# A change to a kernel

A Trainium2 kernel in raw Bass. Each change is traced through the code before it is run; then its result is given, and at the end why.

## The inputs

From the reference program:

~~~python
kernel_name = 'mk_adaln_d1_jaxref_r2_8eb56f'
_drawn_inputs = setup_inputs
def setup_inputs(seed: int=0):
    np.random.seed(seed)
    _w = jnp.asarray
    def _L0_attn_setup():
        import jax, jax.numpy as jnp
        import numpy as np
        DIM = 512
        EPS = 1e-12
        def _rmsnorm(x, gamma):
            norm = jnp.sqrt(jnp.sum(x * x, axis=-1, keepdims=True))
            scale = jnp.asarray(np.sqrt(x.shape[-1]), x.dtype)
            return x / jnp.maximum(norm, EPS) * scale * gamma
        key = jax.random.key(seed)
        k1, k2, k3 = jax.random.split(key, 3)
        b, n, d = (2, 2048, DIM)
        x = jax.random.normal(k1, (b, n, d), dtype=jnp.float32)
        w_qkva = jax.random.normal(k2, (3 * d, d), dtype=jnp.float32) * (1.0 / np.sqrt(d))
        gamma = jnp.ones((d,), dtype=jnp.float32)
        return {'x': x, 'gamma': gamma, 'w_qkva': w_qkva}
    _L0_attn_in = _L0_attn_setup()
    def _L0_ffn_setup():
        import jax, jax.numpy as jnp
        import numpy as np
        K = 2
        CAP_FACTOR = 1.25
        key = jax.random.key(seed)
        ks = jax.random.split(key, 6)
        B, T, C, H, E = (8, 1024, 512, 2048, 8)
        return {'x': jax.random.normal(ks[0], (B, T, C), dtype=jnp.float32), 'Wr': jax.random.normal(ks[1], (C, E), dtype=jnp.float32) * 0.02, 'W1': jax.random.normal(ks[2], (E, C, H), dtype=jnp.float32) * 0.02, 'b1': jax.random.normal(ks[3], (E, H), dtype=jnp.float32) * 0.02, 'W2': jax.random.normal(ks[4], (E, H, C), dtype=jnp.float32) * 0.02, 'b2': jax.random.normal(ks[5], (E, C), dtype=jnp.float32) * 0.02}
    _L0_ffn_in = _L0_ffn_setup()
    _L0_c = _w((lambda *s: np.random.randn(*s).astype(np.float32) * 0.05)(4, 512))
    _L0_wmod = _w((lambda *s: np.random.randn(*s).astype(np.float32) * 0.05)(512, 6 * 512) * 512 ** (-0.5))
    _d = {'L0_attn_x': _L0_attn_in['x'], 'L0_attn_gamma': _L0_attn_in['gamma'], 'L0_attn_w_qkva': _L0_attn_in['w_qkva'], 'L0_ffn_Wr': _L0_ffn_in['Wr'], 'L0_ffn_W1': _L0_ffn_in['W1'], 'L0_ffn_b1': _L0_ffn_in['b1'], 'L0_ffn_W2': _L0_ffn_in['W2'], 'L0_ffn_b2': _L0_ffn_in['b2'], 'L0_c': _L0_c, 'L0_wmod': _L0_wmod}
    _x0 = _d['L0_attn_x']
    _d['L0_attn_x'] = jax.random.normal(jax.random.fold_in(jax.random.key(seed), 1), (4, 2048, 512), dtype=_x0.dtype)
    del _x0
    return _d
def setup_inputs(seed=0):
    import zlib
    import numpy as np
    out = dict(_drawn_inputs(seed))
    spreads = {'L0_attn_gamma': (1.0, 0.2)}
    factors = {'L0_ffn_Wr': 4.154,
     'L0_ffn_W1': 4.39,
     'L0_ffn_b1': 8.0,
     'L0_ffn_W2': 3.63,
     'L0_ffn_b2': 26.619}
    for name, (base, spread) in spreads.items():
        noise = np.random.default_rng([zlib.crc32(name.encode()), seed]).standard_normal(out[name].shape)
        drawn = base * np.exp(spread * noise) if base else spread * noise
        out[name] = jnp.asarray(drawn.astype(out[name].dtype))
    for name, factor in factors.items():
        out[name] = (out[name] * factor).astype(out[name].dtype)
    return out
~~~

## The kernel

This version passes the check below. Parts that the changes do not touch are left out, as marked.

~~~python
from contextlib import ExitStack
import concourse.bass as bass
from concourse import mybir
ALU = mybir.AluOpType
ACT = mybir.ActivationFunctionType
AX = mybir.AxisListType.X
F32 = mybir.dt.float32
F16 = mybir.dt.float16
I32 = mybir.dt.int32
ABSMAX = bass.bass_isa.ReduceOp.absmax
P = 128
B, T, D = 4, 2048, 512
TOKENS = B * T
KC = D // P
E = 8
H = 2048
HC = H // P
CAP = int(T / E * 1.25)
SLOTS = B * CAP
NSLOTS = E * SLOTS
BLK = 512
TB = BLK // P
NB = TOKENS // BLK
BPB = T // BLK
UNIT = 2 * CAP
UT = UNIT // P
ROW = 2 * D + 8
META = D
KEXP = 4
HID_SHIFT = 2.0 ** -9
B1_SHIFT = 2.0 ** -18
# ... lines 32 to 39 stand in the diff
MOD_BANK = {0: 6, 1: 5, 2: 2, 3: 3, 4: 4, 5: 1}
MOD_DONE = {1: 1, 0: 2, 2: 5, 3: 6, 4: 7, 5: 8}
ROW_DONE = {0: 3, 1: 4, 2: 5, 3: 6, 4: 7, 5: 8}
WQ_LINKS = 12
WLINKS = 20
W2_MAX = (14, 16, 18, 20)
W2_SCALE = 21
W2_HI = (24, 26, 28, 30)
W2_LO = (25, 27, 29, 31)
NP = HC // 2
PERIOD = 7
SLOT_P1, SLOT_P2, SLOT_P6, SLOT_P5, SLOT_P7, SLOT_P4, SLOT_P3 = 0, 3, 4, 6, 8, 12, 16
SLOT_R0, SLOT_R1, SLOT_H11, SLOT_R2, SLOT_H22, SLOT_Q21, SLOT_H21, SLOT_H12 = 1, 5, 5, 9, 11, 13, 14, 18
SLOT_C11, SLOT_L11, SLOT_C22, SLOT_L22, SLOT_L21, SLOT_C12, SLOT_L12 = 4, 6, 10, 12, 15, 17, 20
NSLOT = PERIOD * (NP - 1) + SLOT_L12 + 1
NLINK = 12
PLAIN = 2
W2_NEXT = 6
EXPONENT = 0x7F800000
def build_program(nc, x, gamma, wq, wr, w1, b1, w2, b2, ct, wmod, out):
    xf = x.rearrange("b t d -> (b t) d")
    rows = nc.dram_tensor("slot_rows", [NSLOTS, ROW // 2], I32, kind="Internal").ap()
    mod_rows = nc.dram_tensor("mod_rows", [B, MODW], F32, kind="Internal").ap()
    with ExitStack() as ctx:
        def sb(name, shape, dt):
            return ctx.enter_context(nc.sbuf_tensor(name, shape, dt))
# ... lines 66 to 98 left out
        h2T = part(8 * BLK // 2).bitcast(F16).rearrange("p (c n) -> p c n", c=8)
# ... lines 100 to 103 left out
        silcb = h2T.rearrange("p c n -> p (c n)").bitcast(F32)[:, 0:KC * P].rearrange("p (c n) -> p c n", c=KC)
# ... lines 105 to 130 left out
        def scn_of(n):
            return scn_late if n >= NB - 2 else scn
        def sig_of(n):
            return sig_late if n == NB - 1 else sig
# ... lines 135 to 142 left out
        upper = sb("upper", [P, P], F16)
        ones = sb("ones", [P, P], F16)
# ... lines 145 to 152 left out
        wrs = sb("wrs", [P, 2, KC, E], F16)
# ... lines 154 to 164 left out
        mxr = sb("mxr", [P, 1], F32)
        maxd = sb("maxd", [P, 3], F32)
        ones32 = sb("ones32", [P, P], F32)
        mg0 = sb("mg0", [P, 4], F32)
        ex0 = sb("ex0", [P, 4], F32)
        sc0 = sb("sc0", [P, 4], F32)
        is0 = sb("is0", [P, 4], F32)
        iq = sb("iq", [P, 2], F32)
        mrow = sb("mrow", [P, 4], F32)
        half = sb("half", [P, TB], F32)
        eps = sb("eps", [P, TB], F32)
        sum1 = sb("sum1", [P, TB], F32)
        nm1 = sb("nm1", [P, 2, TB], F32)
        vs1 = sb("vs1", [P, TB], F32)
        rs1 = sb("rs1", [P, TB], F32)
        ss1 = sb("ss1", [P, TB], F32)
        rn1 = sb("rn1", [P, TB], F32)
        sum2 = sb("sum2", [P, TB], F32)
        nm2 = sb("nm2", [P, 2, TB], F32)
        vs2 = sb("vs2", [P, TB], F32)
# ... lines 185 to 190 stand in the diff
        eqt = sb("eqt", [P, TB, E], F32)
        wgt = sb("wgt", [P, TB, E], F32)
        oh = sb("oh", [P, 2, TB, E], F32)
        wsl = sb("wsl", [P, 2, TB, E], F32)
        mh = sb("mh", [P, TB, E], F16)
        cm = sb("cm", [P, E], F16)
        cb = sb("cb", [P, E], F16)
        cs = sb("cs", [P, E], F32)
        rv = sb("rv", [P, 6, TB], F32)
        ex2 = sb("ex2", [P, TB], F32)
        pv = sb("pv", [P, 2, TB], F32)
        pmx = sb("pmx", [1, 1], F32)
        pmy = sb("pmy", [P, 2], F32)
        slf = sb("slf", [P, 2, TB], F32)
        sli = sb("sli", [P, 2, 2, TB], I32)
        idi = sb("idi", [P, TB], I32)
        idf = sb("idf", [P, TB], F32)
        ecur = sb("ecur", [P, 1], F32)
        meta = sb("meta", [P, 2, UT, 3], F32)
        midx = sb("midx", [P, 2, UT], I32)
# ... lines 211 to 219 left out
        bank = [ctx.enter_context(nc.psum_tensor(f"bank{i}", [P, 512], F32)) for i in range(8)]
        bank_a, bank_kv, bank_q, bank_t, bank_r = bank[0], bank[1:3], bank[3:5], bank[5:7], bank[7]
        def turn_bank(n, t):
            return (bank[5], bank[6], bank[4], bank[7])[t] if n == NB - 1 else bank_t[t % 2]
# ... lines 224 to 267 left out
        s_xn = sem("s_xn")
# ... lines 269 to 286 left out
        s_ex = sem("s_ex")
        s_rt = sem("s_rt")
# ... lines 289 to 297 left out
        s_wlo = sem("s_wlo")
# ... lines 299 to 348 left out
        def wait(eng, s, value):
            if isinstance(value, int) and value <= 0:
                return
            eng.wait_ge(s, value)
# ... lines 353 to 355 left out
        def attn_steps(step):
            for i in range(NB):
                step(i // 4, i % 4, i)
        def has(i, off):
            return 0 <= i + off < NB
        def rel(q, j, off):
            return q + (j + off) // 4, (j + off) % 4
        def rt_at(q, j):
            return (BPB * NRT + 1) * q + NRT * j + NRT + 1
# ... lines 365 to 380 left out
        def _(sp):
            def load_x(q, j):
                sp.dma_start(xbuf[:, j, :, :], tok(xf, 4 * q + j)).then_inc(s_x[j], 16)
            def load_mod(q, k, s):
                src = mod_rows[bass.ds(q, 1), k * D:(k + 2) * D].to_broadcast([P, 2 * D])
# ... lines 386 to 402 left out
            def fill(e, b):
# ... lines 404 to 406 left out
                sp.dma_start(rows[whole:whole + 2 * P, :].rearrange("(t p) n -> p t n", p=P),
                             zrow[:, :].unsqueeze(1).to_broadcast([P, 2, ROW // 2])).then_inc(s_init, 16)
                sp.dma_start(rows[half:half + P // 2, :], zrow[z0:z0 + P // 2, :]).then_inc(s_init, 16)
            def turn_x(q, j):
                n = 4 * q + j
                wait_alone(sp, s_qkv, 12 * (n - 1))
                for t in range(TB):
                    wait_alone(sp, s_xlo, TB * n + t + 1)
                    sp.dma_start_transpose(xns[:, j % 2, :, :, t * P:(t + 1) * P].rearrange("p s c n -> p (s c) n"),
                                           xrow[:, t, :]).then_inc(s_xn, 16)
            def turn_h(q, j):
                n = 4 * q + j
                wait_alone(sp, s_lg, TB * n)
                for t in range(TB):
                    wait_alone(sp, s_rlo, TB * n + t + 1)
                    sp.dma_start_transpose(h2T[:, :, t * P:(t + 1) * P], row[:, j % 2, t, 0:2 * D]).then_inc(s_ht, 16)
            def step(q, j, i):
# ... lines 424 to 431 left out
                if i == NB - 1:
                    sp.wait_ge(s_scn, KC * (NB - 1))
                    for k in range(2):
                        sp.wait_ge(s_send[k], 16 * 2 * TB * NB // 4)
# ... lines 436 to 445 left out
                if j == 2 and i + 2 < NB:
# ... lines 447 to 470 left out
            def load_w2(e):
                for c in range(4):
                    wait(sp, s_wlo, 8 * e + c + 1)
# ... lines 474 to 476 left out
            def load_b(e):
# ... lines 478 to 481 left out
                sp.dma_start(b2t, b2[e:e + 1, :].to_broadcast([P, D])).then_inc(s_b2, 16)
            def bring(n, q, src):
                if n == 0:
                    sp.wait_ge(s_wlo, 6)
# ... lines 486 to 502 left out
            def load_gb():
                sp.wait_ge(s_lg, TB * NB)
                sp.wait_ge(s_h2, TB * NB)
                for v in range(2):
                    for k, (p0, p1, b) in ((0, (0, P, 0)), (1, (0, P // 2, 0)), (1, (P // 2, P, 1)), (2, (0, P, 1))):
                        sp.dma_start(gbt[p0:p1, v, k, :], mod_rows[2 * v + b:2 * v + b + 1, 5 * D:6 * D]
                                     .to_broadcast([p1 - p0, D])).then_inc(s_gb, 16)
            def experts():
                load_w2(0)
                out_rows(NB - 1)
                turn_h(B - 1, BPB - 1)
                sp.wait_ge(s_h1, TB * NB)
# ... lines 515 to 517 left out
                for k in range(2):
                    sp.wait_ge(s_send[k], 16 * 2 * TB * NB // 2)
# ... lines 520 to 547 left out
            sp.dma_start(shb[:, :, :], mod_rows[:, 6 * D:6 * D + 2].unsqueeze(0).to_broadcast([P, B, 2])).then_inc(s_shb, 16)
# ... lines 549 to 551 left out
        def _(pool):
# ... lines 553 to 555 left out
            g.memset(upper[:, :], 1.0).then_inc(s_const, 1)
# ... lines 557 to 562 left out
            g.affine_select(out=upper[:, :], in_=upper[:, :], compare_op=ALU.is_ge, fill=0.0, base=-1,
# ... lines 564 to 568 left out
            def rstd1(n):
                wait(pool, s_var1, TB * n + TB)
                wait(pool, s_h1, TB * n)
                g.tensor_tensor(rs1[:, :], vs1[:, :], eps[:, :], ALU.add).then_inc(s_r1a, 1)
# ... lines 573 to 580 left out
            def rstd2(n):
                wait(pool, s_var2, TB * n + TB)
                wait(pool, s_h2, TB * n)
                g.tensor_tensor(rs2[:, :], vs2[:, :], eps[:, :], ALU.add).then_inc(s_r2a, 1)
                wait(pool, s_r2a, n + 1)
                g.tensor_tensor(rs2[:, :], rs2[:, :], half[:, :], ALU.pow).then_inc(s_r2, 1)
            def step(q, j, i):
# ... lines 588 to 592 left out
                if has(i, -2):
                    pq, pj = rel(q, j, -2)
                    wait_alone(pool, s_rt, rt_at(pq, pj) + NRT + (pj == BPB - 1))
# ... lines 596 to 616 left out
            def scatter(n):
                q, j = n // 4, n % 4
                wait_alone(pool, s_rt, rt_at(q, j) + NRT + (j == BPB - 1))
# ... lines 620 to 625 left out
            rstd2(NB - 1)
            g.partition_all_reduce(pmy[:, 1:2], pmy[:, 0:1], P, ABSMAX).then_inc(s_warm, 1)
            scatter(NB - 2)
            all_max(0, 1)
            scatter(NB - 1)
            for k in range(4):
                pool.wait_ge(s_out[k], 16 * BPB)
            for e in range(E):
                for u in range(2):
                    if e + 1 < E and u == 1:
                        all_max(e + 1, 1)
                    for t in range(UT):
# ... lines 638 to 641 left out
                        g.indirect_dma_start(
                            out=out, out_offset=bass.IndirectOffsetOnAxis(ap=midx[:, u, t:t + 1], axis=0),
                            in_=yo[:, i % 2, :], in_offset=None, compute_op=ALU.add).then_inc(s_add[i % 2], 16)
# ... lines 645 to 647 left out
        def _(act):
# ... lines 649 to 679 left out
                    a.activation(dst, h1[:, t, :], ACT.Square, scale=float(D) ** -0.5 / XSCALE,
                                 accum_out=ss1[:, t:t + 1]).then_inc(s_sq, 1)
            def hi1(n):
                wait(act, s_xn, 16 * TB * n)
                wait(act, s_rn, n + 1)
                for t in range(TB):
                    a.activation(xrow[:, t, 0:D], h1[:, t, :], ACT.Copy, scale=rn1[:, t:t + 1]).then_inc(s_xhi, 1)
            def mean2(q, j):
                n = 4 * q + j
                wait(act, s_x2, TB * n + TB)
                wait(act, s_a2, TB * n)
                a.activation(nm2[:, 0, :], sum2[:, :], ACT.Copy, scale=-1.0 / D).then_inc(s_nm2, 1)
                a.activation(nm2[:, 1, :], sum2[:, :], ACT.Copy, scale=-(float(D) ** -1.5)).then_inc(s_nm2, 1)
            def var2(n, t0, t1):
                if t0 == 0:
                    wait(act, s_nm2, 2 * n + 2)
                    wait(act, s_r2, n)
                for t in range(t0, t1):
                    wait(act, s_var2, TB * n + t - 1)
                    a.activation(junk[:, 1 + t % 2, :], xbuf[:, n % 4, t, :], ACT.Square, bias=nm2[:, 1, t:t + 1],
# ... lines 700 to 708 stand in the diff
                    if n >= 2:
                        sent(n - 2)
                    wait(act, s_ht, 16 * TB * (n - 1))
                for t in range(t0, t1):
                    wait(act, s_h2, TB * n + t + 1)
                    a.activation(row[:, n % 2, t, 0:D], h2[:, t, :], ACT.Copy).then_inc(s_rhi, 1)
            def sent(n):
                wait(act, s_send[n % 2], 2 * TB * 16 * (n // 2 + 1))
            stats1(0, 0)
            act.wait_ge(s_modmm, MOD_DONE[0])
            a.activation(mods[:, 0, :], bank[0][:, :], ACT.Copy).then_inc(s_mod0, 1)
            def mod_copy(m):
                act.wait_ge(s_modmm, ROW_DONE[m])
                if m == 5:
                    act.wait_ge(s_modc, 1)
                a.activation(modr[0:B, m * D:(m + 1) * D], bank[MOD_BANK[m]][0:B, :], ACT.Copy,
                             bias=1.0 if m in (1, 4) else 0.0).then_inc(s_modc2, 1)
            square(0)
            hi1(0)
            mod_copy(0)
# ... lines 729 to 738 left out
            def sigmoid(n, c):
                wait(act, s_qkv, 12 * n + 3 * c + 1)
                wait(act, s_scn, KC * n + c - 1)
                if n == NB - 1 and c == 0:
                    act.wait_ge(s_out[1], 16 * BPB)
                    act.wait_ge(s_a2, TB * (NB - 2))
                a.activation(sig_of(n)[:, c % 2, :], bank_a[:, :], ACT.Sigmoid, scale=iq[:, 0:1]).then_inc(s_sig, 1)
            def step(q, j, i):
                n = 4 * q + j
                if has(i, 0):
                    sigmoid(n, 0)
                if has(i, 1):
                    square(n + 1)
                if has(i, -1):
                    pq, pj = rel(q, j, -1)
                    mean2(pq, pj)
                if has(i, 1):
                    hi1(n + 1)
                if has(i, 0):
                    sigmoid(n, 1)
                if has(i, -2):
                    exps(n - 2)
                if has(i, -1):
                    var2(n - 1, 0, TB)
                if has(i, 0):
                    sigmoid(n, 2)
                    sigmoid(n, 3)
                if has(i, -1):
# ... lines 767 to 774 stand in the diff
                wait(act, s_wch, WLINKS * e + (20 if which else 11))
                if which == 0:
                    wait(act, s_modw if e == 0 else s_mm1, 64 if e == 0 else 4 * HC * e)
                    d = w1s[0][:, c, :]
                else:
                    wait(act, s_mm2, 2 * UT * e + 1)
                    if e == 0:
                        act.wait_ge(s_y, KC * NB)
                    d = w2s[:, 0, 4 * c:4 * c + 4, :].rearrange("p c d -> p (c d)")
                a.activation(d, stage[:, c, :], ACT.Copy, scale=wsc[:, which:which + 1]).then_inc(s_whi, 1)
            def w_hi(e, which):
                for c in range(4):
                    w_hi_quarter(e, which, c)
            attn_steps(step)
            def last_block(i):
                n = NB - 1
                if i == 2:
                    mean2(B - 1, BPB - 1)
                if i in (3, 4):
                    var2(n, 2 * (i - 3), 2 * (i - 3) + 2)
# ... lines 795 to 800 left out
            act.wait_ge(s_t2, TB * NB)
            def plain_unit(u):
                act.wait_ge(s_b1s, 1)
                for i in range(2 * HC):
                    hb, b = i // 2, i % 2
                    wait(act, s_mm1, 2 * HC * u + i + 1)
                    wait(act, s_hlo, 2 * HC * u + i + 1)
                    bias = b1s[:, 2 * u + b, hb:hb + 1]
                    src = bank_h[i % 4][:, 0:CAP]
                    a.activation(rt[:, i % 4, :], src, ACT.Relu, bias=bias, scale=HID_SHIFT).then_inc(s_r, 1)
                    a.activation(hid[:, 0, hb, b * CAP:(b + 1) * CAP], src, ACT.Relu, bias=bias,
                                 scale=HID_SHIFT).then_inc(s_hhi, 1)
                    if u == 0:
                        last_block(i)
                        if i in W2_HI:
                            w_hi_quarter(0, 1, W2_HI.index(i))
# ... lines 817 to 872 left out
            def sums_hi(e, f):
                for k, (w, q) in enumerate(((w_s1, 3), (w_s3, 2), (w_s2, 0), (w_s4, 1))):
# ... lines 875 to 879 left out
            act.wait_ge(s_t2, TB * NB)
# ... lines 881 to 902 left out
        def _(dve):
            v_ = nc.vector
            links = [0]
            def link(ins):
                links[0] += 1
                ins.then_inc(s_dch, 1)
                dve.wait_ge(s_dch, links[0])
            dve.sem_inc(s_rt, NRT + 1)
            dve.sem_inc(s_hlo, 4)
            dve.sem_inc(s_yd, 2)
            for e in range(E):
                v_.memset(rev[:, :, e:e + 1], float(E - e)).then_inc(s_cd, 1)
                v_.memset(lim[:, e:e + 1], float(e * SLOTS + CAP)).then_inc(s_cd, 1)
                v_.memset(cm[:, e:e + 1], e * SLOTS / P).then_inc(s_cd, 1)
# ... lines 917 to 919 left out
            v_.memset(ones[:, :], 1.0).then_inc(s_cd, 1)
# ... lines 921 to 923 left out
            def apply1(q, j, part):
                n = 4 * q + j
                if part == 0:
# ... lines 927 to 930 left out
                    for t in range(TB):
                        v_.scalar_tensor_tensor(h1[:, t, :], xbuf[:, j, t, :], nm1[:, 0, t:t + 1], mods[:, 1, :],
                                                ALU.add, ALU.mult).then_inc(s_a1, 1)
                else:
# ... lines 935 to 937 left out
                    for t in range(TB):
                        wait(dve, s_a1, TB * n + t + 1)
                        v_.scalar_tensor_tensor(h1[:, t, :], h1[:, t, :], rs1[:, t:t + 1], mods[:, 0, :],
                                                ALU.mult, ALU.add).then_inc(s_h1, 1)
# ... lines 942 to 946 left out
            def apply2(q, j, part):
                n = 4 * q + j
                if part == 0:
# ... lines 950 to 953 left out
                    for t in range(TB):
                        v_.scalar_tensor_tensor(h2[:, t, :], xbuf[:, j, t, :], nm2[:, 0, t:t + 1], mods[:, 3, :],
                                                ALU.add, ALU.mult).then_inc(s_a2, 1)
                else:
                    wait(dve, s_r2, n + 1)
                    for t in range(TB):
                        wait(dve, s_a2, TB * n + t + 1)
                        v_.scalar_tensor_tensor(h2[:, t, :], h2[:, t, :], rs2[:, t:t + 1], mods[:, 2, :],
                                                ALU.mult, ALU.add).then_inc(s_h2, 1)
            def add_y(n, j, t):
                wait(dve, s_t2, TB * n + t + 1)
                wait(dve, s_nm2, 2 * n)
                v_.scalar_tensor_tensor(xbuf[:, j, t, :], turn_bank(n, t)[:, :], 1.0, xbuf[:, j, t, :],
                                        ALU.mult, ALU.add, accum_out=sum2[:, t:t + 1]).then_inc(s_x2, 1)
            def pow2(lk, mx, ex, s_out, i_out):
                lk(v_.tensor_scalar(mx, mx, TINY, None, ALU.max))
                lk(v_.tensor_scalar(ex.bitcast(I32), mx.bitcast(I32), EXPONENT, None, ALU.bitwise_and))
                lk(v_.tensor_scalar(s_out.bitcast(I32), ex.bitcast(I32), -1.0, float((254 + KEXP) << 23),
                                    ALU.mult, ALU.add))
                lk(v_.tensor_scalar(i_out.bitcast(I32), ex.bitcast(I32), float(-(KEXP << 23)), None, ALU.add))
# ... lines 974 to 981 left out
            def gate(m):
# ... lines 983 to 986 left out
                link(v_.scalar_tensor_tensor(gsrc, modt[0:B, 0:D], -1.0, modt[0:B, D:2 * D], ALU.add, ALU.mult))
            wlinks = [0]
            def wlink(ins):
                wlinks[0] += 1
                ins.then_inc(s_wch0, 1)
                dve.wait_ge(s_wch0, wlinks[0])
            dve.wait_ge(s_silc, 1)
            v_.tensor_copy(silcb, silc[:, :, 0:1].to_broadcast([P, KC, P])).then_inc(s_silb, 1)
            dve.wait_ge(s_modmm, MOD_DONE[1])
            v_.tensor_scalar(mods[:, 1, :], bank[1][:, :], 1.0, None, ALU.add).then_inc(s_modc, 1)
# ... lines 997 to 1025 left out
            wlink(v_.tensor_scalar(wrs[:, 0, :, :], wrr[:, :, :], sc0[:, 1:2], None, ALU.mult))
            wlink(v_.scalar_tensor_tensor(wrs[:, 1, :, :], wrr[:, :, :], sc0[:, 1:2], wrs[:, 0, :, :],
# ... lines 1028 to 1052 left out
            def mix(q, j, c):
# ... lines 1054 to 1058 left out
                if n == NB - 2 and c == 0:
                    dve.wait_ge(s_out[0], 16 * BPB)
                v_.tensor_tensor_scan(scn_of(n)[:, c, :], sig_of(n)[:, c % 2, :], bank_kv[c % 2][:, :],
                                      0.0 if j == 0 else scn_of(n - 1)[:, c, BLK - 1:BLK],
                                      ALU.mult, ALU.add).then_inc(s_scn, 1)
                wait(dve, s_scn, k + 1)
                wait(dve, s_qkv, 12 * n + 3 * c + 3)
                wait(dve, s_t2, TB * n)
                v_.scalar_tensor_tensor(yT[:, c, :], bank_q[c % 2][:, :], cga[:, c:c + 1], scn_of(n)[:, c, :],
                                        ALU.mult, ALU.mult).then_inc(s_y, 1)
            def lo2(n, j):
                for t in range(TB):
                    wait(dve, s_rhi, TB * n + t + 1)
                    v_.tensor_tensor(row[:, j % 2, t, D:2 * D], h2[:, t, :], row[:, j % 2, t, 0:D],
                                     ALU.subtract).then_inc(s_rlo, 1)
            def rlink(r0, k):
                def lk(ins):
                    k[0] += 1
                    ins.then_inc(s_rt, 1)
                    wait(dve, s_rt, r0 + k[0])
                return lk
            def bc(ap):
                return ap.unsqueeze(2).to_broadcast([P, TB, E])
# ... lines 1082 to 1089 stand in the diff
                lk(v_.tensor_reduce(rv[:, 1, :], wgt[:, :, :], AX, ALU.max))
                lk(v_.tensor_tensor(oh[:, 0, :, :], rev[:, :, :], bc(rv[:, 1, :]), ALU.is_equal))
                lk(v_.scalar_tensor_tensor(dlg2[:, :, :], oh[:, 0, :, :], -BIG, dlg[:, :, :], ALU.mult, ALU.add))
                lk(v_.tensor_reduce(rv[:, 2, :], dlg2[:, :, :], AX, ALU.max))
                lk(v_.tensor_tensor(eqt[:, :, :], dlg2[:, :, :], bc(rv[:, 2, :]), ALU.subtract))
                lk(v_.scalar_tensor_tensor(wgt[:, :, :], eqt[:, :, :], 0.0, rev[:, :, :], ALU.is_ge, ALU.mult))
                lk(v_.tensor_reduce(rv[:, 3, :], wgt[:, :, :], AX, ALU.max))
                lk(v_.tensor_tensor(oh[:, 1, :, :], rev[:, :, :], bc(rv[:, 3, :]), ALU.is_equal))
                lk(v_.tensor_tensor(mh[:, :, :], oh[:, 0, :, :], oh[:, 1, :, :], ALU.add))
            def route_place(q, j):
                n = 4 * q + j
                lk = rlink(rt_at(q, j), [NCH])
                wait(dve, s_pos, n + 1)
                pos = bank_r[:, 64:64 + TB * E].rearrange("p (t e) -> p t e", t=TB)
                lk(v_.tensor_tensor(eqt[:, :, :], pos, lim[:, :].unsqueeze(1).to_broadcast([P, TB, E]), ALU.is_ge))
                lk(v_.scalar_tensor_tensor(wgt[:, :, :], eqt[:, :, :], FAR, pos, ALU.mult, ALU.add))
                for k in range(2):
                    lk(v_.tensor_tensor(wsl[:, k, :, :], oh[:, k, :, :], wgt[:, :, :], ALU.mult))
                wait(dve, s_ex, 2 * n + 2)
                lk(v_.tensor_reduce(rv[:, 4, :], prb[:, :, :], AX, ALU.add))
                lk(v_.reciprocal(pv[:, 0, :], rv[:, 4, :]))
                lk(v_.tensor_tensor(pv[:, 1, :], pv[:, 0, :], ex2[:, :], ALU.mult))
                wait(dve, s_send[n % 2], 2 * TB * 16 * (n // 2))
                lk(v_.tensor_reduce(slf[:, :, :], wsl[:, :, :, :], AX, ALU.add))
# ... lines 1114 to 1116 left out
                lk(v_.tensor_scalar(rowf[:, j % 2, :, META + 2], rv[:, 1, :], -1.0, float(E), ALU.mult, ALU.add))
                if j == BPB - 1:
                    lk(v_.tensor_scalar(cb[:, :], cb[:, :], CAP / P, None, ALU.add))
                    lk(v_.tensor_copy(cm[:, :], cb[:, :]))
                    lk(v_.tensor_scalar(lim[:, :], lim[:, :], float(CAP), None, ALU.add))
                else:
                    lk(v_.tensor_reduce(cs[:, :], mh[:, :, :].rearrange("p t e -> p e t"), AX, ALU.add))
                    lk(v_.tensor_tensor(cm[:, :], cm[:, :], cs[:, :], ALU.add))
                ids = rowf[:, j % 2, :, META + 3]
                lk(v_.tensor_scalar(ids, ids, float(2 * BLK), None, ALU.add))
            def step(q, j, i):
# ... lines 1128 to 1139 left out
                    add_y(n - 1, pj, 1)
                if has(i, 1):
                    apply1(nq, nj, 1)
                if has(i, -1):
                    add_y(n - 1, pj, 2)
                    add_y(n - 1, pj, 3)
                if i == 0:
                    gates_done()
                if has(i, 0) and j == 0:
                    wait(dve, s_y, KC * n)
                    wait(dve, s_cga, 1 if i == 0 else 0)
                    v_.tensor_copy(cga[:, :], gaS[:, :, q]).then_inc(s_cga, 1)
                    wait(dve, s_cga, 2 * q + 2)
                if has(i, 0):
                    mix(q, j, 0)
                if has(i, -2):
                    route_choose(oq, oj)
                if has(i, -1):
                    apply2(pq, pj, 0)
                if has(i, 1):
# ... lines 1160 to 1190 stand in the diff
                    assert links[0] == MOD_LINKS
                    for u in range(2):
# ... lines 1193 to 1202 stand in the diff
            def w_link(e, which, k, ins):
                ins.then_inc(s_wch, 1)
                wait(dve, s_wch, WLINKS * e + 11 * which + k)
            def w_max_quarter(e, which, c):
                wait(dve, s_stg[c], 16 * (2 * e + which + 1))
                v_.tensor_reduce(wmx[:, c:c + 1], stage[:, c, :], AX, ALU.max,
                                 apply_absolute_value=True).then_inc(s_wch, 1)
            def w_scale_head(e, which):
                def lk(k, ins):
                    w_link(e, which, k, ins)
                if which == 0:
                    wait(dve, s_b1, 16 * (e + 1))
                    lk(5, v_.tensor_reduce(wmx[:, 6:7], b1r[:, :], AX, ALU.max, apply_absolute_value=True))
                    lk(6, v_.tensor_scalar(wmx[:, 4:5], wmx[:, 6:7], shmax[:, 0:1], None, ALU.mult))
                else:
                    wait(dve, s_wch, WLINKS * e + 11 * which + 4)
                lk(7 - 2 * which, v_.tensor_reduce(wmx[:, 5:6], wmx[:, 0:5 - which], AX, ALU.max))
                return 7 - 2 * which
            def w_scale_tail(e, which, k0):
                k = [k0]
                def lk(ins):
                    k[0] += 1
                    w_link(e, which, k[0], ins)
# ... lines 1226 to 1239 left out
            def b1_scale(e):
# ... lines 1241 to 1243 left out
                for b in range(B):
                    ins = v_.tensor_scalar(b1s[:, b, :], b1r[:, :], wsc[:, 0:1], shb9[:, b:b + 1], ALU.mult, ALU.mult)
                ins.then_inc(s_b1s, 1)
            def w_lo(e, which, c):
                wait(dve, s_whi, 8 * e + 4 * which + c + 1)
                if which == 0:
                    hi, lo = w1s[0][:, c, :], w1s[1][:, c, :]
                else:
                    hi, lo = (w2s[:, s, 4 * c:4 * c + 4, :].rearrange("p c d -> p (c d)") for s in range(2))
                if e == 0 and which == 1 and c == 0:
                    for k in range(4):
                        dve.wait_ge(s_out[k], 16 * BPB)
                v_.scalar_tensor_tensor(lo, stage[:, c, :], wsc[:, which:which + 1], hi,
                                        ALU.mult, ALU.subtract).then_inc(s_wlo, 1)
# ... lines 1258 to 1261 left out
            def outputs(e, u, t):
# ... lines 1263 to 1270 left out
                v_.scalar_tensor_tensor(yv[:, i % 2, :], bank_y[i % 2][:, :], inv2[:, u, kind:kind + 1], b2t,
                                        ALU.mult, ALU.add).then_inc(s_yd, 1)
# ... lines 1273 to 1276 left out
            def last_block(i):
                n, q, j = NB - 1, B - 1, BPB - 1
# ... lines 1279 to 1297 left out
            def n_link(e, k, ins):
                ins.then_inc(s_nch, 1)
# ... lines 1300 to 1315 left out
            def scale_tail(e, which):
                k = [8 if which else 3]
                def lk(ins):
                    k[0] += 1
                    n_link(e, k[0], ins)
# ... lines 1321 to 1323 left out
            def pair_step(v, p, k):
                n = pairs_to(v) + p
                if k == SLOT_C11:
                    wait(dve, s_r0, n + 1)
                    wait(dve, s_p2, n + 1)
                    v_.scalar_tensor_tensor(part_of[:, n % 2, :], bank_p2[:, 0:CAP], HID_SHIFT, part_of[:, n % 2, :],
                                            ALU.mult, ALU.add).then_inc(s_c11, 1)
# ... lines 1331 to 1334 left out
                if k == SLOT_C22:
                    wait(dve, s_p5, n + 1)
                    wait(dve, s_r2c, n + 1)
                    v_.scalar_tensor_tensor(part_of[:, 5 + n % 2, :], bank_v[n % 2][:, 0:CAP], HID_SHIFT,
                                            part_of[:, 5 + n % 2, :], ALU.mult, ALU.add).then_inc(s_c22, 1)
# ... lines 1340 to 1348 left out
                if k == SLOT_C12:
                    wait(dve, s_r1c, n + 1)
                    wait(dve, s_p3, n + 1)
                    v_.scalar_tensor_tensor(part_of[:, 2 + n % 3, :], bank_v[n % 2][:, 0:CAP], HID_SHIFT,
                                            part_of[:, 2 + n % 3, :], ALU.mult, ALU.add).then_inc(s_c12, 1)
# ... lines 1354 to 1366 left out
            def blocks_lo(e, f):
                for k, (w, q) in enumerate(((w_11, 0), (w_12, 1), (w_22, 3))):
                    wait(dve, s_ahi, 3 * (2 * (e - 1) + f) + k + 1)
                    w_rest(w, q, f, s_alo)
            def sums(e, f):
# ... lines 1372 to 1376 left out
                v_.tensor_tensor(q3, q2, q3, ALU.add).then_inc(s_ssum, 1)
# ... lines 1378 to 1383 left out
            def sums_lo(e, f):
                for k, (w, q) in enumerate(((w_s1, 3), (w_s3, 2), (w_s2, 0), (w_s4, 1))):
                    wait(dve, s_shi, 4 * (2 * (e - 1) + f) + k + 1)
                    w_rest(w, q, f, s_rel[q])
            def x_sums(v):
# ... lines 1389 to 1396 left out
                v_.tensor_tensor(x32[:, :, :], x_raw[:, 0:KC, :], x_raw[:, KC:2 * KC, :], ALU.add).then_inc(s_x32, 1)
# ... lines 1398 to 1408 left out
            def plain_unit(u):
                for i in range(2 * HC):
                    hb, b = i // 2, i % 2
                    cols = slice(b * CAP, (b + 1) * CAP)
                    wait(dve, s_hhi, 2 * HC * u + i + 5)
                    v_.tensor_tensor(hid[:, 1, hb, cols], rt[:, i % 4, :], hid[:, 0, hb, cols],
                                     ALU.subtract).then_inc(s_hlo, 1)
                    if u == 0:
                        last_block(i)
                        if i in W2_MAX:
                            w_max_quarter(0, 1, W2_MAX.index(i))
                        if i == W2_SCALE:
                            w_scale(0, 1)
                        if i in W2_LO:
                            w_lo(0, 1, W2_LO.index(i))
# ... lines 1424 to 1479 left out
            for e in range(E):
# ... lines 1481 to 1485 left out
                for u in range(2):
# ... lines 1487 to 1493 left out
                    v_.tensor_tensor(gt[:, 2, :], gt[:, 0, :], gt[:, 1, :], ALU.add).then_inc(s_gate, 1)
# ... lines 1495 to 1506 left out
                v_.tensor_scalar(ecur[:, :], ecur[:, :], 1.0, None, ALU.add).then_inc(s_gate, 1)
                wait(dve, s_gate, 7 * e + 7)
        @block.tensor
        def _(pe):
            mm, tr = nc.tensor.matmul, nc.tensor.transpose
            pe.sem_inc(s_mm2, 1)
            pe.wait_ge(s_silc, 1)
            def mod_spread(m):
                wm = stage[:, m, :].rearrange("p (c n) -> p c n", c=KC)
                pe.wait_ge(s_wmod[m], 16)
                for c in range(KC):
                    ins = mm(bank[m][:, :], silcb[:, c, :], wm[:, c, :], start=c == 0, stop=c == KC - 1)
                ins.then_inc(s_modmm, 1)
            def mod_mm(m):
                wm = (stage[:, m, :] if m < 4 else wmod_hi[:, m - 4, :]).rearrange("p (c n) -> p c n", c=KC)
                pe.wait_ge(s_wmod[m], 16)
                for c in range(KC):
                    ins = mm(bank[MOD_BANK[m]][0:B, :], silc[:, c, :], wm[:, c, :], start=c == 0, stop=c == KC - 1)
                ins.then_inc(s_modmm, 1)
# ... lines 1526 to 1534 left out
            mm(bank[7][:, P:P + 3], ones32[0:3, :], maxd[0:3, :], start=True, stop=True).then_inc(s_maxt, 1)
# ... lines 1536 to 1539 left out
            def turn_gate():
                pe.wait_ge(s_dch, 4)
                for c in range(KC):
                    ins = tr(bank[7][:, 256 + c * B:256 + (c + 1) * B],
                             modr[0:B, 2 * D + c * P:2 * D + (c + 1) * P], ident32[0:B, 0:B])
                ins.then_inc(s_gat, 1)
            def turn_y(q, j, t, i):
                n = 4 * q + j
                wait(pe, s_y, KC * n)
                if n == NB:
                    wait(pe, s_x2, TB * (n - 1))
                    wait(pe, s_rt, rt_at(B - 1, BPB - 3) + NCH + 2)
                elif t >= 2:
                    wait(pe, s_x2, TB * (n - 1) + t - 1)
                else:
                    wait(pe, s_x2, TB * (n - 2) + t + 3)
                for c in range(KC):
                    ins = tr(turn_bank(n - 1, t)[:, c * P:(c + 1) * P], yT[:, c, t * P:(t + 1) * P], ident32[:, :])
                ins.then_inc(s_t2, 1)
            def logits(n, q, j, t):
                if t == 0:
                    wait(pe, s_rt, rt_at(*rel(q, j, -1)) + NCH + 2)
# ... lines 1562 to 1580 stand in the diff
                dst = (bank_a, bank_kv[c % 2], bank_q[c % 2])[kind]
                if kind == 0:
                    wait(pe, s_sig, KC * n + c)
                elif kind == 1:
                    wait(pe, s_scn, KC * n + c - 1)
                else:
                    wait(pe, s_y, KC * n + c - 1)
                e0 = (2 - kind) * D + c * P
                if c == 0 and kind == 0:
                    wait(pe, s_xn, 16 * TB * (n + 1))
                if n == 0 and c == 0 and kind == 1:
                    pe.wait_ge(s_modc2, 6)
                for kc in range(KC):
                    if n == 0 and c == 0 and kind == 0:
                        pe.wait_ge(s_wqlo, kc + 1)
                    for xs, ws in ((0, 0), (1, 0), (0, 1)):
                        ins = mm(dst[:, :], wqs[:, ws, kc, e0:e0 + P], xns[:, j % 2, xs, kc, :],
                                 start=kc == 0 and xs == 0 and ws == 0, stop=kc == KC - 1 and ws == 1)
                ins.then_inc(s_qkv, 1)
            def step(q, j, i):
                n = 4 * q + j
                oq, oj = rel(q, j, -2)
                for k in range(12):
                    if has(i, 0):
                        qkv(q, j, k // 3, k % 3)
                    if k < 2 and has(i, -1):
                        turn_y(q, j, 2 * k, i)
                        turn_y(q, j, 2 * k + 1, i)
                    if k == 2 and has(i, -2):
                        for t in range(TB):
                            logits(n - 2, oq, oj, t)
                    if k == 6 and has(i, -2):
# ... lines 1613 to 1622 stand in the diff
            pe.wait_ge(s_modc, 1)
            attn_steps(step)
            def last_block(hb):
                if hb == 0:
                    for t in range(TB):
                        turn_y(B, 0, t, NB)
                if hb == 2:
                    for t in range(TB):
                        logits(NB - 2, B - 1, BPB - 2, t)
                if hb == 5:
                    positions(NB - 2, B - 1, BPB - 2)
                if hb == 10:
                    for t in range(TB):
                        logits(NB - 1, B - 1, BPB - 1, t)
                if hb == 13:
                    positions(NB - 1, B - 1, BPB - 1)
            def bank_free(i):
                if i == 0:
                    pe.wait_ge(s_sig, KC * NB)
                if i in (1, 2):
                    pe.wait_ge(s_scn, KC * NB + i - 2)
# ... lines 1644 to 1650 stand in the diff
                        for ws, xs in ((0, 0), (0, 1), (1, 0)):
                            for b in range(2):
                                i = 2 * hb + b
                                if kc == 0 and ws == 0 and xs == 0:
# ... lines 1655 to 1660 stand in the diff
                                if kc == KC - 1 and ws == 1:
                                    ins.then_inc(s_mm1, 1)
                    if u == 0:
                        last_block(hb)
            def product(dst, w, xs_of, i, j, p, first, last):
                for c in range(2):
                    for ws, xs in ((0, 0), (0, 1), (1, 0)):
                        ins = mm(dst[:, 0:CAP], w[ws][:, c, p * P:(p + 1) * P],
                                 xs_of[:, KC * xs + 2 * i + c, j * CAP:(j + 1) * CAP],
                                 start=first and c == 0 and ws == 0 and xs == 0,
                                 stop=last and c == 1 and ws == 1, skip_group_check=True)
                return ins
            def pair_step(v, p, k):
                n = pairs_to(v) + p
                u_bank, v_bank = bank_u[n % 3], bank_v[n % 2]
                if k == SLOT_P1:
                    wait(pe, s_h21, n - 2)
                    if n == 0:
                        pe.wait_ge(s_hhi, 2 * HC * PLAIN + 4)
                    if p % 4 == 0 and v % 2 == 0:
# ... lines 1681 to 1701 left out
            def second_layer(v):
                e, u = v // 2, v % 2
                for t in range(UT):
                    i = UT * u + t
                    wait(pe, s_yd, 2 * UT * e + i + 1)
                    if v == 0 and t == 1:
                        pe.wait_ge(s_rt, rt_at(B - 1, BPB - 1) + NCH + 2)
# ... lines 1709 to 1711 left out
                    for k in range(HC):
                        hc = k if v < PLAIN else k // 2 + NP * (k % 2)
                        if t == 0 and v < PLAIN:
                            wait(pe, s_hlo, 2 * HC * v + 2 * hc + 6)
                            if v == 0 and hc % 4 == 0:
                                wait(pe, s_wlo, 4 + hc // 4 + 1)
# ... lines 1718 to 1721 left out
                        for hs, ws in ((0, 0), (0, 1), (1, 0)):
                            ins = mm(bank_y[i % 2][:, :], hid[:, hs, hc, t * P:(t + 1) * P], w2s[:, ws, hc, :],
                                     start=k == 0 and hs == 0 and ws == 0, stop=k == HC - 1 and hs == 1)
                    ins.then_inc(s_mm2, 1)
# ... lines 1726 to 1759 left out
~~~

## The check

Each version is built for the chip and then run in the instruction-level simulator with its race detector on. The run must end, and the outputs must be finite and agree with the reference within bounds. A version can fail by a data race, a semaphore race, a deadlock, NaN or inf, wrong values, a read of memory that it has not written, or a refusal by the build. The simulator fills memory that was never written with NaN and refuses most reads of bytes that still belong to an earlier tile.

## Change 1, to the kernel above

~~~diff
--- before.py
+++ after.py
@@ -32,8 +32,8 @@
 TINY = 2.0 ** -100
 FAR = 1.0e6
 MODW = 6 * D + 8
-NCH = 12
-NRT = 26
+NCH = 14
+NRT = 28
 XSCALE = 16.0
 BIG = 1.0e30
 MOD_LINKS = 14
@@ -185,6 +185,7 @@
         rs2 = sb("rs2", [P, TB], F32)
         rev = sb("rev", [P, TB, E], F32)
         lim = sb("lim", [P, E], F32)
+        lgs = sb("lgs", [P, TB, E], F32)
         dlg = sb("dlg", [P, TB, E], F32)
         prb = sb("prb", [P, TB, E], F32)
         dlg2 = sb("dlg2", [P, TB, E], F32)
@@ -700,9 +701,9 @@
                                  scale=float(D) ** -0.5, accum_out=vs2[:, t:t + 1]).then_inc(s_var2, 1)
             def exps(n):
                 r0 = rt_at(n // 4, n % 4)
-                wait(act, s_rt, r0 + 2)
+                wait(act, s_rt, r0 + 4)
                 a.activation(prb[:, :, :], dlg[:, :, :], ACT.Exp, scale=ir[:, 0:1]).then_inc(s_ex, 1)
-                wait(act, s_rt, r0 + 7)
+                wait(act, s_rt, r0 + 9)
                 a.activation(ex2[:, :], rv[:, 2, :], ACT.Exp, scale=ir[:, 0:1]).then_inc(s_ex, 1)
             def row_hi(n, t0, t1):
                 if t0 == 0:
@@ -767,8 +768,8 @@
                     row_hi(n - 1, 0, TB)
                 if has(i, 2):
                     stats1(*rel(q, j, 2))
-                if 3 <= i <= 5:
-                    w_hi_quarter(0, 0, i - 3)
+                if 6 <= i <= 8:
+                    w_hi_quarter(0, 0, i - 6)
                 if i == 14:
                     w_hi_quarter(0, 0, 3)
             def w_hi_quarter(e, which, c):
@@ -1082,8 +1083,11 @@
             def route_choose(q, j):
                 n = 4 * q + j
                 lk = rlink(rt_at(q, j), [0])
-                raw = bank_r[:, 0:TB * E].rearrange("p (t e) -> p t e", t=TB)
+                both = bank_r[:, 0:2 * TB * E].rearrange("p (t s e) -> p t s e", t=TB, s=2)
+                raw = lgs[:, :, :]
                 wait(dve, s_lg, TB * n + TB)
+                lk(v_.tensor_copy(lgs[:, :, :], both[:, :, 1, :]))
+                lk(v_.tensor_tensor(lgs[:, :, :], both[:, :, 0, :], lgs[:, :, :], ALU.add))
                 lk(v_.tensor_reduce(rv[:, 0, :], raw, AX, ALU.max))
                 lk(v_.tensor_tensor(dlg[:, :, :], raw, bc(rv[:, 0, :]), ALU.subtract))
                 lk(v_.scalar_tensor_tensor(wgt[:, :, :], dlg[:, :, :], 0.0, rev[:, :, :], ALU.is_ge, ALU.mult))
@@ -1160,31 +1164,33 @@
                     lo1(n + 1)
                 if has(i, 0):
                     mix(q, j, 1)
+                if i == 15:
+                    dve.wait_ge(s_xn, 16 * TB * NB)
+                    w_lo(0, 0, 0)
                 if has(i, -2):
                     route_place(oq, oj)
                 if i == 1:
                     scales_done()
-                if i == 2:
-                    for c in (2, 3):
-                        w_max_quarter(0, 0, c)
+                if 1 <= i <= 4:
+                    w_max_quarter(0, 0, i - 1)
+                if i == 4:
                     w_scale_head(0, 0)
                 if has(i, -1):
                     apply2(pq, pj, 1)
                 if i == 15:
-                    dve.wait_ge(s_xn, 16 * TB * NB)
-                    w_lo(0, 0, 0)
                     w_lo(0, 0, 1)
                 if has(i, 0):
                     mix(q, j, 2)
                 if i == 15:
                     w_lo(0, 0, 2)
-                    w_lo(0, 0, 3)
-                if i == 2:
+                if i == 4:
                     pm_reduce()
                 if has(i, -1):
                     lo2(n - 1, pj)
                 if has(i, 0):
                     mix(q, j, 3)
+                if i == 15:
+                    w_lo(0, 0, 3)
                 if i == 0:
                     dve.wait_ge(s_modc2, 6)
                     gate(5)
@@ -1193,10 +1199,7 @@
                         v_.tensor_scalar(rowf[:, u, :, META + 3], idf[:, :], float((u - 2) * BLK), None,
                                          ALU.add).then_inc(s_cd, 1)
                     dve.wait_ge(s_cd, 4 * E + 7)
-                if i == 1:
-                    for c in (0, 1):
-                        w_max_quarter(0, 0, c)
-                if i == 2:
+                if i == 4:
                     pm_copy()
                     w_scale_tail(0, 0, 7)
                     b1_scale(0)
@@ -1562,19 +1565,19 @@
                     if n == NB - 2:
                         wait(pe, s_x2, TB * NB)
                 wait(pe, s_ht, 16 * TB * (n + 1))
-                for k, (xs, ws) in enumerate(((0, 0), (0, 1), (1, 0))):
-                    for c in range(KC):
-                        ins = mm(bank_r[:, t * E:(t + 1) * E], h2T[:, 4 * xs + c, t * P:(t + 1) * P], wrs[:, ws, c, :],
-                                 start=k == 0 and c == 0, stop=k == 2 and c == KC - 1)
+                o = bank_r[:, 2 * t * E:2 * (t + 1) * E]
+                for c in range(KC):
+                    mm(o, h2T[:, c, t * P:(t + 1) * P], wrs[:, :, c, :], start=c == 0, stop=False)
+                for c in range(KC):
+                    ins = mm(o[:, 0:E], h2T[:, KC + c, t * P:(t + 1) * P], wrs[:, 0, c, :], start=False, stop=c == KC - 1)
                 ins.then_inc(s_lg, 1)
             def positions(n, q, j):
                 wait(pe, s_rt, rt_at(q, j) + NCH)
-                for t in range(TB):
-                    o = bank_r[:, 64 + t * E:64 + (t + 1) * E]
-                    mm(o, upper[:, :], mh[:, t, :], start=True, stop=False)
-                    for k in range(t):
-                        mm(o, ones[:, :], mh[:, k, :], start=False, stop=False)
-                    ins = mm(o, ones[:, :], cm[:, :], start=False, stop=True)
+                o = bank_r[:, 64:64 + TB * E].rearrange("p (t e) -> p t e", t=TB)
+                mm(o, upper[:, :], mh[:, :, :], start=True, stop=False)
+                for k in range(TB - 1):
+                    mm(o[:, k + 1:, :], ones[:, :], mh[:, k:k + 1, :].to_broadcast([P, TB - 1 - k, E]), start=False, stop=False)
+                ins = mm(o, ones[:, :], cm[:, :].unsqueeze(1).to_broadcast([P, TB, E]), start=False, stop=True)
                 ins.then_inc(s_pos, 1)
             def qkv(q, j, c, kind):
                 n = 4 * q + j
@@ -1613,10 +1616,10 @@
                         positions(n - 2, oq, oj)
                     if i == 0 and k == 1:
                         turn_gate()
-                    if i == 2 and k == 9:
+                    if i == 4 and k == 9:
                         pe.wait_ge(s_wch, 7)
                         tr(bank[7][0:1, 384:512], wmx[:, 5:6], ident32[:, :]).then_inc(s_pmt, 1)
-                    if i == 2 and k == 11:
+                    if i == 4 and k == 11:
                         pe.wait_ge(s_pm, 1)
                         mm(bank[7][:, 300:301], ones32[0:1, :], pmx[0:1, 0:1], start=True, stop=True).then_inc(s_pmt, 1)
             pe.wait_ge(s_mod0, 1)
@@ -1644,7 +1647,6 @@
                 if i == 3:
                     pe.wait_ge(s_y, KC * NB - 1)
             def plain_unit(u):
-                pe.wait_ge(s_wlo, 4)
                 pe.wait_ge(s_xt, 16 * (u + 1))
                 for hb in range(HC):
                     for kc in range(KC):
@@ -1655,6 +1657,8 @@
                                     wait(pe, s_hhi, 2 * HC * u + i + 1)
                                     if u == 0:
                                         bank_free(i)
+                                if u == 0 and hb == 0 and ws == 1 and b == 0:
+                                    wait(pe, s_wlo, kc + 1)
                                 ins = mm(bank_h[i % 4][:, 0:CAP], w1s[ws][:, kc, hb * P:(hb + 1) * P],
                                          xT_of(u)[:, 4 * xs + kc, b * CAP:(b + 1) * CAP],
                                          start=kc == 0 and ws == 0 and xs == 0, stop=kc == KC - 1 and ws == 1)
~~~

### Trace

1. Inventory, in diff order.
- `NCH` 12 to 14 and `NRT` 26 to 28: every `rt_at` value and every `s_rt` threshold.
- New SBUF tensor `lgs` [P, TB, E] F32, 128 bytes per partition.
- `exps`: `s_rt` thresholds +2 to +4 and +7 to +9.
- ACT `step`: `w_hi_quarter(0, 0, 0..2)` moves from i=3..5 to i=6..8.
- `route_choose`: two new DVE links; logits are read as `[t, s, e]` over `bank_r[:, 0:64]`.
- DVE `step`: `w_lo(0,0,0)` and the `s_xn` wait go before `route_place`; `w_lo(0,0,3)` goes after `mix` 3; the maxima spread over i=1..4; scale head, `pm_reduce`, `pm_copy`, tail and `b1_scale` move from i=2 to i=4.
- PE `logits`: 8 matmuls instead of 12, the first four with 16 columns. `positions`: 5 matmuls over three-dimensional outputs with broadcasts.
- PE `step`: transpose and broadcast on `bank[7]` move from i=2 to i=4.
- PE `plain_unit`: `pe.wait_ge(s_wlo, 4)` removed; per-`kc` waits added.

2. Does `NCH = 14` equal the links? In order: copy 1, add 2, `rv[0]` 3, `dlg` 4, `wgt` 5, `rv[1]` 6, `oh[0]` 7, `dlg2` 8, `rv[2]` 9, `eqt` 10, `wgt` 11, `rv[3]` 12, `oh[1]` 13, `mh` 14. Exactly 14. `route_place` starts at `[NCH]` and is unchanged; NRT − NCH was 14 and is 14. The initial `dve.sem_inc(s_rt, NRT + 1)` equals `rt_at(0, 0)` = 29. For block 1 `rt_at(0,1)` = 57 = 29+28; for q=1, j=0 it is 113+29 = 142 = 29+4·28+1, the extra link of `j == BPB - 1`. The counts agree.

3. `exps`: `dlg` is link 4 and `rv[:, 2, :]` is link 9, matching `r0 + 4` and `r0 + 9`. Can block n+1 overwrite `dlg` while ACT reads it? `route_place` waits `s_ex >= 2n+2` first, so no.

4. New operands. `tensor_copy(lgs, both[:, :, 1, :])` reads PSUM and writes SBUF. The add takes one PSUM input and one SBUF input; the Trainium skill's PSUM page allows VectorE at most one tensor input from PSUM. The copy is followed by a semaphore wait through `lk`, so the same-engine read-after-write is covered. `lgs` is fully written before it is read.

5. Logits layout. For t=0, `o` = columns 0:16; for t=3, 48:64. `wrs[:, :, c, :]` is [P, 2, 8], so columns 0:8 receive hi·Whi and 8:16 hi·Wlo. The second loop adds lo·Whi into `o[:, 0:E]` with start False, where the bits were set by this group's first matmul. The view `(t s e)` gives s=0 at 16t and s=1 at 16t+8. The sum has the same three products as before. Each `start` clears bits only, so earlier t data survive.
Columns 8:16 get no matmul with `stop` True. On the chip the stop flag has no effect; whether the group check (hinted at by `skip_group_check=True` in `product`) tracks by bank or by column is not printed. The output is [P,16] against a moving [P,2,8]: 16 elements on each side. These two are residual risks.

6. Does 0:64 meet other uses of `bank_r`? Positions begin at 64 and end at 96; the printed scratch columns are 128:131, 256:272, 300 and 384:512. No overlap. `positions` waits `rt_at + NCH`, after both PSUM-reading links; the next `logits` waits `NCH + 2`, after the two links that read `pos`. No bank collision between PE and DVE there.

7. `positions` by hand. First: upper·mh_t for all t. k=0: `o[:, 1:, :]`, three blocks, gets ones·mh_0; k=1: two blocks get mh_1; k=2: one block gets mh_2. Last: cm on all four. Block t holds upper·mh_t + the sum over k<t + cm, identical to the old loop. Widths 3, 2, 1 match `TB - 1 - k`. A repeated source is only a zero-step read, and every sum is a small integer in fp32.

8. Scale chain at i=4. `w_max_quarter(0,0,i-1)` gives `s_wch` 1..4 at i=1..4; head links 5, 6, 7 follow. PE at k=9 waits 7. DVE has by then finished `route_place` for block 2, so PE's write into bank 7 meets no reader. Is there a cycle? PE k=9 needs `s_sig` 4n+3, whose sigmoid waits `s_scn` 4n+1, given by `mix` 0. `pm_reduce` stands after `mix` 2 and needs only k=9's transpose; k=11 needs `s_y` 4n+2 from `mix` 2 and then `s_pm`. `pm_copy` stands after `mix` 3. No cycle.

9. Could step 5's logits write bank 7 while `pm_copy` reads column 300? PE step 5 runs `turn_y` t=2 at k=1 first, waiting `s_x2 >= TB*4 + 1`, which is `add_y(4, .., 0)` in DVE step 5, after `pm_copy` in the queue. The logits come at k=2. That orders it.

10. The maximum of quarter 0 at i=1 now stands before `mix` 2 and `lo2`, earlier than the old place at the end of step 1. If SP issued the `stage[0]` load only after `turn_h(0,0)`, which needs `lo2(0)`, that would deadlock. The SP lines are left out. The old i=2 wait for quarters 2 and 3 stood in this same mid-step position, one step later. This one stays open, with moderate risk.

11. `w_hi` at i=6..8 waits `s_wch` 11. The tail runs at DVE step 4, so this is available; leaving it at i=3 would have been the dangerous choice. ACT at step 6 cannot hold DVE step 4 back. Its readers are `w_lo` at i=15 and PE later.

12. `w_lo(0,0,0)` before `route_place` waits `s_xn` = 1024, the turns of block 15. Those need `lo1(15)` from DVE step 14 and `s_qkv` 168 from PE step 13. Both are earlier. What `w1s[1]` overlays is left out. `w_lo` 3 after `mix(15,3)` holds up only SP's `load_w2` and PE's new wait; neither feeds `mix`, whose `s_out` waits precede `experts()` as far as printed.

13. The removed `s_wlo` 4 wait also protected `w1s[0]`, which is now read at ws=0 before any `s_wlo` wait. Is there another order? At i=0 `bank_free(0)` waits `s_sig >= 64`. The 64th sigmoid is `sigmoid(15,3)` in ACT step 15, after `w_hi_quarter(0,0,3)` at i=14. The PSUM page calls the ScalarE queue strict FIFO, and its increment fires on completion, so all four hi quarters precede. For `w1s[1]`: `wait(pe, s_wlo, kc + 1)` sits at ws==1, b==0, before the first lo read of each kc; by hb=1 the value is 4. For the banks, `bank_free` holds `s_scn` 63 and 64 and `s_y` 63, which match the last readers of banks 1, 2 and 3. Unit 1 comes after all of it.

14. Remaining `s_rt` users (`turn_y` at NB, `second_layer`, GpSimd's `step` and `scatter`) use symbolic names and follow the new constants. `lgs` growth is small; the total cannot be formed.

15. Weighing: the counts, layouts, accumulation and moved waits all close on printed lines. The riskiest new access is PE's read of `w1s[0]` without a `s_wlo` wait, closed by `pe.wait_ge(s_sig, KC * NB)`. What remains is the earlier `s_stg[0]` wait against unseen SP lines and the partial-range `stop`. The forecast is a pass.

Verdict before the run: it passes the check (chance of passing: 77 in 100).

### Result

The version passed the check. It also gave the right result on a Trainium2 chip.

## Why change 1 passed

A near version failed with a data race:

~~~text
RaceCondition: Single-core race (core 0)
READ(dlg) without proper synchronization with prior op WRITE(dlg) which is DVE instruction #183, but this READ is only synchronized with DVE instructions through #181.
Prior Instruction I-7192 : DVE TensorTensor wait:S[s_rt]>=32 out=[dt.float32@dlg_set:[[32, 128], [1, 32]]] in=[dt.float32@lgs_set:[[32, 128], [1, 32]], dt.float32@rv_set:[[24, 128], [1, 4], [0, 8]]] op=AluOpType.subtract  update:S[s_rt]++1
Current Instruction I-2852 : ACT Activation wait:S[s_rt]>=31 out=[dt.float32@prb_set:[[32, 128], [1, 32]]] in=[dt.float32@dlg_set:[[32, 128], [1, 32]], 0, dt.float32@ir_set:[[1, 128], [1, 1]], 0] func=ActivationFunctionType.Exp  update:S[s_ex]++1
~~~

From that version to this one:

~~~diff
--- before.py
+++ after.py
@@ -702,7 +702,7 @@
             def exps(n):
                 r0 = rt_at(n // 4, n % 4)
-                wait(act, s_rt, r0 + 2)
+                wait(act, s_rt, r0 + 4)
                 a.activation(prb[:, :, :], dlg[:, :, :], ACT.Exp, scale=ir[:, 0:1]).then_inc(s_ex, 1)
-                wait(act, s_rt, r0 + 7)
+                wait(act, s_rt, r0 + 9)
                 a.activation(ex2[:, :], rv[:, 2, :], ACT.Exp, scale=ir[:, 0:1]).then_inc(s_ex, 1)
             def row_hi(n, t0, t1):
~~~

Two new links at the head of `route_choose`, the copy into `lgs` and the add, push every later link up by two. With `NRT = 28`, `rt_at(0, 0)` is 29, the copy completes at 30, the add at 31, `rv[0]` at 32 and the `dlg` subtraction at 33. ACT reads `dlg` in `exps`, so its count must move too.

The near version kept `wait(act, s_rt, r0 + 2)`. Its message shows exactly that: the Activation waits `s_rt>=31`, while the TensorTensor that writes `dlg` itself waits `s_rt>=32`. The Exp was ordered after DVE instruction #181, the add, and not after #183, the subtraction. This version waits `r0 + 4`, which is 33. The second threshold follows the same count: `rv[:, 2, :]` is link 9, hence `r0 + 9`; the old 7 would have been met two links early, a pair the message does not name.

The deciding rule comes from the message and the code: a cross-engine read must wait for a count from which the writer's completion follows, here the count that the writer's own increment produces. `NCH = 14` keeps `positions` and `route_place` in step with the same chain.

PE's first reads of `w1s[0]` stay ordered through `pe.wait_ge(s_sig, KC * NB)`: the 64th sigmoid follows all four hi quarters on ACT's FIFO queue.

The trace in hindsight. Step 2's recount with step 3's matching of links 4 and 9 decided it; that is the near version's fault.

Step 6, "No overlap", is false: `turn_bank` gives `bank[7]` for block 15, t=3, and `turn_y` writes columns 0:512. That is held by its wait on `rt_at(B - 1, BPB - 3) + NCH + 2` and by `logits` waiting `s_x2` at 64 for block 14.

Step 8, "`s_y` 4n+2 from `mix` 2", is false: `mix` 1 gives 4n+2.

Step 12, "holds up only SP's `load_w2` and PE's new wait", is false: `bring` waits `s_wlo` 6 and `second_layer` waits from 5.

Steps 10 and 12 rested on left-out lines. The pass settles step 5's doubts and step 10's deadlock doubt.

To carry over. When links are added inside a counted semaphore chain, recount the writer's position for every literal offset used by another engine, since updating the chain-length constants does not move those literals.
